# A change to a kernel

A Trainium2 kernel in raw Bass. Each change is traced through the code before it is run; then its result is given, and at the end why.

## The inputs

The reference program's inputs, by name, type and shape:

~~~text
L0_attn_x: float32 [4, 1024, 256]
L0_attn_w_qkv: float32 [6144, 256]
L0_attn_w_out: float32 [256, 2048]
L0_ffn_up_kernel: float32 [256, 1024]
L0_ffn_up_bias: float32 [1024]
L0_ffn_down_kernel: float32 [1024, 256]
L0_ffn_down_bias: float32 [256]
~~~

## The kernel

This version passes the check below. Parts that the changes do not touch are left out, as marked.

~~~python
import math
from contextlib import ExitStack
import numpy as np
import concourse.bass as bass
from concourse import mybir
F32 = mybir.dt.float32
F32R = mybir.dt.float32r
U32 = mybir.dt.uint32
ACT = mybir.ActivationFunctionType
ALU = mybir.AluOpType
AXX = mybir.AxisListType.X
BATCH, SEQ, DIM = 4, 1024, 256
HEADS, HEAD = 16, 128
FF = 1024
P = 128
TOK = BATCH * SEQ
TILES = TOK // P
BT = SEQ // P
CT = DIM // P
FT = FF // P
BLOCK = 32
SCALE = 1.0 / math.sqrt(HEAD)
EPS = 1e-5
HALF = SEQ // 2
PAIRS = BATCH * HEADS // 2
PAIRS_PER_SEQ = HEADS // 2
CHUNK = 2 * P
QUARTERS = SEQ // CHUNK
SEQ_CHUNKS = HEADS * QUARTERS
PAIR_GROUPS = 12
QUAD = 32
QUADS = P // QUAD
CHUNK_MOVES = 2 * QUADS
WCOLS = 6 * HEAD
MX_COLS = 2 * DIM * FF // P
ROUNDS = PAIRS // 2
SEQ_ROUNDS = PAIRS_PER_SEQ // 2
MX_STEP = MX_COLS // ROUNDS
LN_STEP = TILES // ROUNDS
MX_HALF = MX_COLS // 2
SPLIT = 2
def layer(nc, d):
    with ExitStack() as ctx:
        def sb(name, shape, dt=F32):
            return ctx.enter_context(nc.sbuf_tensor(name, shape, dt))
        def sem(name):
            return ctx.enter_context(nc.semaphore(name))
        def pb(name, shape):
            return ctx.enter_context(nc.psum_tensor(name, shape, F32))
        w_split = nc.dram_tensor("w_qkv_parts", [PAIRS_PER_SEQ, P, 2, CT, WCOLS], F32, kind="Internal").ap()
        wo_split = nc.dram_tensor("w_out_parts", [PAIRS_PER_SEQ, P, 2, 2, DIM], F32, kind="Internal").ap()
        ident = sb("ident", [P, P])
        cos = sb("cos", [P, SEQ])
# ... lines 54 to 65 left out
        p_hi = seq_parts[:, 3, 0].rearrange("p c s -> p (c s)")[:, 0:2 * SPLIT * CHUNK].rearrange(
            "p (s a j q) -> p s a j q", s=2, a=2 * QUADS, j=SPLIT)
        v_lo = seq_parts[:, 3, 1].rearrange("p c s -> p (c s)")[:, 0:4 * SPLIT * HEAD].rearrange(
            "p (b j d) -> p b j d", b=2, j=SPLIT)
        rope_a = sb("rope_a", [P, 2, HALF])
# ... lines 71 to 73 left out
        keys_first = sb("keys_first", [P, 2, 2 * QUADS, BT, QUAD], F32R)
# ... lines 75 to 107 left out
        slot_ps = pb("slot_ps", [P, 2, 512])
# ... lines 109 to 113 left out
        FIRST_BANKS = [w_ps[:, :], o_ps[:, :], s_ps[1][:, 0:512], s_ps[1][:, 512:1024], slot_ps[:, 0], slot_ps[:, 1],
# ... lines 115 to 118 left out
        PARTS = {"qk0": slice(0, 256), "qk1": slice(256, 512), "v": slice(512, 768)}
# ... lines 120 to 127 left out
        proj_ready = sem("proj_ready")
        rope_in = sem("rope_in")
        first_mult = sem("first_mult")
        first_sum = sem("first_sum")
        first_rotated_hi = sem("first_rotated_hi")
        rope_mult = sem("rope_mult")
        rope_sum = sem("rope_sum")
        rope_hi = sem("rope_hi")
        first_qk_dve = sem("first_qk_dve")
        qk_ready = sem("qk_ready")
        v_ready = sem("v_ready")
        v_lo_ready = sem("v_lo_ready")
        p_hi_ready = sem("p_hi_ready")
        p_lo_ready = sem("p_lo_ready")
        scores_ready = sem("scores_ready")
        max_ready = sem("max_ready")
        probs_ready = sem("probs_ready")
        blocks_turned = sem("blocks_turned")
        keys_moved = [sem(f"keys_moved{n}") for n in range(4)]
        o_ready = sem("o_ready")
# ... lines 148 to 189 left out
        GROUPS = {(2, 1): (0, "qk0", 0), (3, 1): (1, "qk0", 1), (4, 0): (2, "qk0", 2), (4, 1): (3, "v", 0),
                  (5, 0): (4, "qk0", 3), (6, 0): (5, "v", 1), (6, 1): (6, "qk1", 0), (7, 0): (7, "v", 2),
                  (7, 1): (8, "qk1", 1), (0, 0): (9, "qk1", 2), (0, 1): (10, "qk1", 3), (1, 0): (11, "v", 3)}
        FIRST_GROUPS = [(m, *g) for m, g in enumerate((("qk0", 0), ("qk0", 2), ("qk0", 1), ("qk0", 3), ("v", 0), ("v", 1),
                                                       ("qk1", 0), ("v", 2), ("qk1", 1)))]
        V_TILES = (1, 2, 0, 3)
        V_SPLIT = tuple(n for n in range(4) if V_TILES[n] < SPLIT // 2)
        USED = {"qk0": 5, "v": 12, "qk1": 11}
        LN_SLOT, MX_SLOT = (5, 1), (13, 1)
        MX_PARTS = {0: (2,), 2: (3,), 3: (4,), 6: (5,), 7: (6, 7), 8: (8, 9), 10: (10,), 11: (11,), 12: (12,), 15: (0, 1)}
        def group_at(k, slot, last):
            g = GROUPS.get((k % 8, slot))
            if g is None:
                return None
            ahead = k // 8 + (1 if k % 8 >= 2 else 0)
            if last and ahead > 1:
                return None
            return (*g, ahead)
        def qk_number(part, n):
            return n + (4 if part == "qk1" else 0)
        def qk_slot(part, n):
            return (0 if part == "qk0" else 1), 1 - n // 2, n % 2
        PEELED = 4
        def chunk_moves(i, k):
            return (i * 4 + k // 4 + 1) * (CHUNK_MOVES * 16)
        def steps(eng, step):
            for k in range(PEELED):
                step(0, k, True, False)
            with eng.Fori(0, ROUNDS - 1) as i:
                for k in range(PEELED, PEELED + 16):
                    if k < 16:
                        step(i, k, False, False)
                    else:
                        step(i + 1, k - 16, False, False)
            for k in range(PEELED, 18):
                step(ROUNDS - 1, k, False, True)
# ... lines 226 to 228 left out
            def rounds(i, splitting):
                for k in range(PEELED, PEELED + 16):
                    if k < 16:
                        step(i, k, False, False, splitting)
                    else:
                        step(i + 1, k - 16, False, False, splitting)
# ... lines 235 to 244 left out
        GROUPS_FF = TOK // HALF
        GT = HALF // P
        FIRST_HALVES = (slice(0, BT // 2), slice(BT // 2, BT))
        LN_COLS = slice(0, LN_STEP)
        def ln_tile(i):
            return (i * LN_STEP + BT) % TILES
        @block.sync
        def _(sp):
            def load_part(p, pw, part, first=False):
                if not first:
                    sp.wait_ge(w_ready[part], p * 16)
                sp.dma_start(w_raw[:, :, PARTS[part]], d["w_qkv"][pw][:, :, PARTS[part]]).then_inc(w_loaded[part], 16)
            def load_wo(p, pw, h, first=False):
                if not first:
                    sp.wait_ge(wo_ready[h], p * 16)
                sp.dma_start(wo_raw[:, h, :], d["w_out"][pw][:, h, :]).then_inc(wo_loaded[h], 16)
            def store_part(p, part):
                sp.wait_ge(w_ready[part], (p + 1) * 16)
                sp.dma_start(w_split[p][:, :, :, PARTS[part]],
                             w_parts[:, :, :, PARTS[part]].bitcast(F32)).then_inc(w_stored[part], 16)
            def store_wo(p, h):
                sp.wait_ge(wo_ready[h], (p + 1) * 16)
                sp.dma_start(wo_split[p][:, h], wo_parts[:, h].bitcast(F32)).then_inc(wo_stored[h], 16)
            def reload_part(p, part):
                sp.wait_ge(w_stored[part], PAIRS_PER_SEQ * 16)
                sp.wait_ge(proj_ready, (p - 1) * PAIR_GROUPS + USED[part])
                sp.dma_start(w_parts[:, :, :, PARTS[part]].bitcast(F32),
                             w_split[p % PAIRS_PER_SEQ][:, :, :, PARTS[part]]).then_inc(w_ready[part], 16)
            def reload_wo(p, h):
                sp.wait_ge(wo_stored[h], PAIRS_PER_SEQ * 16)
                sp.wait_ge(out_ready, p * 8 - (4 if h == 0 else 0))
                sp.dma_start(wo_parts[:, h].bitcast(F32), wo_split[p % PAIRS_PER_SEQ][:, h]).then_inc(wo_ready[h], 16)
            def load_x(b, half, part):
                cols, from_cols = slice(half * HALF, (half + 1) * HALF), bass.ds(b * SEQ + half * HALF, HALF)
                sp.dma_start(seq_parts[:, 0, part, :, cols].bitcast(F32), d["xnt"][part][:, :, from_cols]).then_inc(x_ready[half], 16)
            def load_y(b, c):
                sp.dma_start(y[:, 2 * c:2 * c + 2, :], d["x"][:, bass.ds(b * BT + 2 * c, 2), :]).then_inc(y_loaded[c], 16)
            def store_y(b, c):
                sp.wait_ge(y_added, b * SEQ_CHUNKS + (SEQ_CHUNKS - QUARTERS + 1 + c))
                sp.dma_start(d["y"][:, bass.ds(b * BT + 2 * c, 2), :], y[:, 2 * c:2 * c + 2, :]).then_inc(y_stored, 16)
            def load_ln(i):
                sp.dma_start(ln_x[:, :, :], d["x"][:, bass.ds(ln_tile(i), LN_STEP), :]).then_inc(ln_loaded, 16)
            def load_mx(i):
                sp.dma_start(mx_raw[:, :], d["mx_rows"][:, bass.ds(i * MX_STEP, MX_STEP)]).then_inc(mx_loaded, 16)
            def store_ln(i):
                sp.wait_ge(ln_lo_ready, i + 1)
                tok = bass.ds(ln_tile(i) * P, LN_STEP * P)
                sp.dma_start(d["xnt"][0][:, :, tok], ln_hi[:, :, :].bitcast(F32)).then_inc(ln_stored, 16)
                sp.dma_start(d["xnt"][1][:, :, tok], ln_lo[:, :, :].bitcast(F32)).then_inc(ln_stored, 16)
            def store_mx(i):
                sp.wait_ge(mx_copied, i + 1)
                sp.dma_start(d["mx"][:, bass.ds(i * MX_STEP, MX_STEP)], mx_turned[:, :]).then_inc(mx_stored, 16)
# ... lines 297 to 313 left out
            def move_tile(c, k, t):
                slot = k % 2
                sp.wait_ge(blocks_turned, c * 2 + t + 1)
                if t == 0 and c >= 2:
                    sp.wait_ge(o_ready, c - 1)
                for a in range(QUADS):
                    sp.dma_start(keys_first[:, slot, t * QUADS + a].rearrange("p j q -> p (j q)").bitcast(F32),
                                 turned_blocks[a * QUAD:(a + 1) * QUAD, slot, t].rearrange("p b j q -> p b (j q)")
                                 ).then_inc(keys_moved[k % 4], 16)
# ... lines 323 to 401 left out
            def load_seq(b):
                for part in range(2):
                    sp.dma_start(seq_parts[:, b % 3, part].bitcast(F32),
                                 d["xnt"][part][:, :, b * SEQ:(b + 1) * SEQ]).then_inc(seq_loaded[b], 16)
            def load_rows(g, n):
                sp.dma_start(y_in[:, n], d["y"][:, bass.ds(g * GT, GT), :]).then_inc(y_in_loaded[n], 16)
            def store_rows(g, n):
                sp.wait_ge(rows_ready, (g + 1) * 2)
                sp.dma_start(d["out"][:, bass.ds(g * GT, GT), :], y_out[:, n]).then_inc(out_stored[n], 16)
# ... lines 411 to 428 left out
        def rope_slot(p, m):
            if isinstance(p, int) and p == 0 and m in (2, 3):
                first_rows = turned_blocks[:, 1].rearrange("p t b j q -> p (t b j q)")[:, (m - 2) * SEQ:(m - 1) * SEQ]
                return first_rows[:, 0:HALF], first_rows[:, HALF:SEQ]
            return rope_a[:, m % 2, :], rope_b[:, m % 2, :]
        def by_remainder(a):
            return a.rearrange("p (j k b) -> p j b k", k=QUAD, b=QUADS)
        def as_remainders(a):
            return a.rearrange("p (j b k) -> p j b k", k=QUAD, b=QUADS)
        FIRST_ROTATED = 4
        FIRST_TAKEN = (0, 2, 1, 3)
        FIRST_PIECES = [(0, slice(0, HALF)), (2, slice(0, CHUNK)), (1, slice(0, HALF)), (2, slice(CHUNK, HALF)), (3, slice(0, HALF))]
        def first_piece(n):
            m, at = FIRST_PIECES[n]
            head, kind, half = qk_slot("qk0", m)
            cols = slice(half * HALF + at.start, half * HALF + at.stop)
            a, b = rope_slot(0, m)
            total, hi, lo = a[:, at], qk_hi[:, head, kind, cols], qk_lo[:, head, kind, cols]
            if kind == 1:
                total, hi, lo = by_remainder(total), as_remainders(hi), as_remainders(lo)
            return a[:, at], b[:, at], cols, total, hi, lo
        LN_OWN = 4
        @block.gpsimd
        def _(pool):
            def rotated_sum(p, part, n):
                m = qk_number(part, n)
                half = qk_slot(part, n)[2]
                cols = slice(half * HALF, (half + 1) * HALF)
                a, b = rope_a[:, m % 2, :], rope_b[:, m % 2, :]
                pool.wait_ge(rope_in, p * 8 + m + 1)
                nc.gpsimd.tensor_tensor(a, a, cos[:, cols], ALU.mult).then_inc(rope_mult, 1)
                nc.gpsimd.tensor_tensor(b, b, sin[:, cols], ALU.mult).then_inc(rope_mult, 1)
                pool.wait_ge(rope_mult, (p * 8 + m - FIRST_ROTATED) * 2 + 2)
                nc.gpsimd.tensor_tensor(a, a, b, ALU.add).then_inc(rope_sum, 1)
            def rotated_low(p, part, n):
                m = qk_number(part, n)
                head, kind, half = qk_slot(part, n)
                cols = slice(half * HALF, (half + 1) * HALF)
                pool.wait_ge(rope_hi, p * 8 + m - FIRST_ROTATED + 1)
                total, hi, lo = rope_a[:, m % 2, :], qk_hi[:, head, kind, cols], qk_lo[:, head, kind, cols]
                if kind == 1:
                    total, hi, lo = by_remainder(total), as_remainders(hi), as_remainders(lo)
                nc.gpsimd.tensor_tensor(lo, total, hi.bitcast(F32), ALU.subtract).then_inc(qk_ready, 1)
            def probs_low(c, k):
                slot = k % 2
                pool.wait_ge(p_hi_ready, c + 1)
                low = keys_first[:, slot, :, 0:SPLIT, :]
                nc.gpsimd.tensor_tensor(low, low.bitcast(F32), p_hi[:, slot, :, :, :].bitcast(F32),
                                        ALU.subtract).then_inc(p_lo_ready, 1)
            def w_low(p, part):
                cols = PARTS[part]
                pool.wait_ge(w_hi_ready[part], p + 1)
                nc.gpsimd.tensor_tensor(w_lo[:, :, cols], w_raw[:, :, cols], w_hi[:, :, cols].bitcast(F32),
                                        ALU.subtract).then_inc(w_ready[part], 16)
            def wo_low(p, h):
                pool.wait_ge(wo_hi_ready[h], p + 1)
                nc.gpsimd.tensor_tensor(wo_lo[:, h, :], wo_raw[:, h, :], wo_hi[:, h, :].bitcast(F32),
                                        ALU.subtract).then_inc(wo_ready[h], 16)
            def guess(n, at):
                pool.wait_ge(ln_var_ready, n + 1)
                nc.gpsimd.tensor_tensor(ln_guess[:, at], ln_var[:, at], minus_half[:, at], ALU.pow).then_inc(ln_guess_ready, 1)
            nc.gpsimd.memset(minus_half[:, :], -0.5).then_inc(half_ready, 1)
            pool.wait_ge(half_ready, 1)
            guess(0, FIRST_HALVES[0])
            guess(1, FIRST_HALVES[1])
            w_low(0, "v")
            w_low(0, "qk1")
            wo_low(0, 0)
            pool.wait_ge(const_loaded, 32)
            rotated_sum(0, "qk1", 0)
            def step(i, k, first, last, splitting):
# ... lines 500 to 502 left out
                        probs_low(c - 1, k - 1)
                    return
                k8 = k % 8
                p = i * 2 + k // 8
                more_pairs = not (last and k >= 8)
                more = splitting and not (isinstance(p, int) and p + 1 >= PAIRS_PER_SEQ)
                if not (first and k == 0):
                    probs_low(c - 1, k - 1)
                if k8 == 0:
                    rotated_low(p, "qk1", 0)
                    rotated_sum(p, "qk1", 1)
                    rotated_sum(p, "qk1", 2)
                if k8 == 1:
                    rotated_low(p, "qk1", 1)
                    rotated_low(p, "qk1", 2)
                    rotated_sum(p, "qk1", 3)
                if k8 == 2:
                    rotated_low(p, "qk1", 3)
                if k8 == 3 and more_pairs:
                    rotated_sum(p + 1, "qk0", 0)
                if k8 == 4 and more_pairs:
                    rotated_low(p + 1, "qk0", 0)
                    rotated_sum(p + 1, "qk0", 1)
                if k8 == 5 and more_pairs:
# ... lines 527 to 546 left out
            steps_splitting(pool, step)
            pool.wait_ge(bias_loaded, 32)
            with pool.Fori(0, GROUPS_FF // 2) as b:
                for n in range(2):
                    pool.wait_ge(y_in_loaded[n], (b + 1) * 16)
                    for t in range(GT):
                        ins = nc.gpsimd.tensor_tensor(y_in[:, n, t], y_in[:, n, t], down_bias[:, :], ALU.add)
                    ins.then_inc(y_biased, 1)
        @block.scalar
        def _(act):
            def w_high(p, part, first=False):
                cols = PARTS[part]
                act.wait_ge(w_loaded[part], (p + 1) * 16)
                if not first:
                    act.wait_ge(proj_ready, (p - 1) * 12 + USED[part])
                    act.wait_ge(w_stored[part], p * 16)
                nc.scalar.activation(w_hi[:, :, cols], w_raw[:, :, cols], ACT.Copy).then_inc(w_hi_ready[part], 1)
            def wo_high(p, h, first=False):
                act.wait_ge(wo_loaded[h], (p + 1) * 16)
                if not first:
                    act.wait_ge(out_ready, p * 8 - (4 if h == 0 else 0))
                    act.wait_ge(wo_stored[h], p * 16)
                nc.scalar.activation(wo_hi[:, h, :], wo_raw[:, h, :], ACT.Copy).then_inc(wo_hi_ready[h], 1)
            def take_group(p, place, part, n, parity, bank, first=False):
                act.wait_ge(proj_ready, p * 12 + place + 1)
                if part == "v":
                    at = 2 * V_TILES[n]
                    rows = v_hi[:, parity, at:at + 2, :] if n in V_SPLIT else v_rows[:, parity, at - SPLIT:at - SPLIT + 2, :]
                    nc.scalar.activation(rows, bank.rearrange("p (a b) -> p a b", a=2), ACT.Copy).then_inc(v_ready, 1)
                    return
                m = qk_number(part, n)
                if first and m == 4:
                    act.wait_ge(first_qk_dve, 1)
                elif first and m == 5:
                    act.wait_ge(first_qk_dve, 3)
                elif not (first and m < 4):
                    act.wait_ge(qk_ready, p * 8 + m - 1)
                scale = SCALE if n // 2 == 1 else 1.0
                a, b = rope_slot(p, m)
                h = HEAD // 2
                nc.scalar.activation(a, bank, ACT.Copy, scale=scale)
                nc.scalar.activation(b[0:h], bank[h:P], ACT.Copy, scale=scale)
                nc.scalar.activation(b[h:P], bank[0:h], ACT.Copy, scale=scale).then_inc(rope_in, 1)
            def rotated_high(p, part, n):
                m = qk_number(part, n)
                head, kind, half = qk_slot(part, n)
                act.wait_ge(rope_sum, p * 8 + m - FIRST_ROTATED + 1)
                total, hi = rope_a[:, m % 2, :], qk_hi[:, head, kind, half * HALF:(half + 1) * HALF]
                if kind == 1:
                    total, hi = by_remainder(total), as_remainders(hi)
                nc.scalar.activation(hi, total, ACT.Copy).then_inc(rope_hi, 1)
            def exponentials(t, k2, first=False):
                if not first:
                    act.wait_ge(blocks_turned, t - 3)
                act.wait_ge(max_ready, t + 1)
                col = k2 % 16
                nc.scalar.activation(probs[:, k2 % 4, :], s_ps[k2 % 2][:, :], ACT.Exp, bias=neg_max[:, col:col + 1],
                                     accum_out=row_sum[:, col:col + 1]).then_inc(probs_ready, 1)
            def probs_high(i, k):
                act.wait_ge(keys_moved[k % 4], chunk_moves(i, k))
                nc.scalar.activation(p_hi[:, k % 2], keys_first[:, k % 2, :, 0:SPLIT, :].bitcast(F32),
                                     ACT.Copy).then_inc(p_hi_ready, 1)
            def high_out(c, slot):
                act.wait_ge(o_ready, c + 1)
                nc.scalar.activation(o_hi[:, slot, :], o_ps[:, 0:CHUNK], ACT.Copy).then_inc(o_hi_ready, 1)
            def squares(n, x, at):
                act.wait_ge(ln_mean_ready, n + 1)
                for t in range(at.start, at.stop):
                    if t >= LN_STEP:
                        act.wait_ge(ln_sq_ready, t - LN_STEP + 1)
                    nc.scalar.activation(ln_xn[:, t % LN_STEP, :], x[:, t, :], ACT.Square, bias=ln_mean[:, t:t + 1],
                                         accum_out=ln_sq[:, t:t + 1]).then_inc(ln_sq_ready, 1)
            def mean(n, loaded):
                act.wait_ge(ln_loaded, loaded * 16)
                for t in range(LN_STEP):
                    ins = nc.scalar.activation(ln_xn[:, t, :], ln_x[:, t, :], ACT.Copy, scale=-1.0 / DIM,
                                               accum_out=ln_mean[:, t:t + 1])
                ins.then_inc(ln_mean_ready, 1)
            def normalise(n):
                act.wait_ge(ln_link, n * LN_OWN + 4)
                act.wait_ge(ln_sq_ready, (n - 2) * LN_STEP + BT + LN_STEP)
                for t in range(LN_STEP):
                    nc.scalar.activation(ln_xn[:, t, :], ln_x[:, t, :], ACT.Identity, bias=ln_mean[:, t:t + 1]).then_inc(ln_centred, 1)
                for t in range(LN_STEP):
                    act.wait_ge(ln_centred, (n - 2) * LN_STEP + t + 1)
                    ins = nc.scalar.activation(ln_xn[:, t, :], ln_xn[:, t, :], ACT.Identity, scale=ln_rstd[:, t:t + 1])
                ins.then_inc(ln_xn_ready, 1)
            def first_x_high(h):
                for c in range(CT):
                    act.wait_ge(first_turned, h * CT + c + 1)
                    cols = slice(h * HALF, (h + 1) * HALF)
                    nc.scalar.activation(x_hi[:, c, cols], s_ps[c][:, cols], ACT.Copy).then_inc(first_hi, 1)
            def first_take(m):
                place, part, n = FIRST_GROUPS[m]
                take_group(0, place, part, n, 0, FIRST_BANKS[m], True)
            def first_rotated_high(n):
                _, _, _, total, hi, _ = first_piece(n)
                act.wait_ge(first_sum, n + 1)
                nc.scalar.activation(hi, total, ACT.Copy).then_inc(first_rotated_hi, 1)
# ... lines 646 to 670 left out
            def step(i, k, first, last, splitting):
# ... lines 672 to 689 left out
                if k == 3 and not first:
                    act.wait_ge(ln_stored, i * 32)
                    act.wait_ge(mx_stored, i * 16)
                def take(slot, g):
                    take_group(i * 2 + g[3], *g[:3], g[3] % 2, slot_ps[:, slot])
                g_before = None if tail or (first and k == 0) else group_at(k - 1, 1, last)
                if g_before and k % 8 != 1:
                    take(1, g_before)
                if (k - 1, 1) == LN_SLOT:
                    act.wait_ge(ln_turned, i + 1)
                    nc.scalar.activation(ln_hi[:, :, :], slot_ps[:, 1].rearrange("p (a b) -> p a b", a=CT),
                                         ACT.Copy).then_inc(ln_hi_ready, 1)
                if (k - 1, 1) == MX_SLOT:
                    act.wait_ge(mx_turned_ready, i + 1)
                    nc.scalar.activation(mx_turned[:, :], slot_ps[:, 1, 0:MX_STEP], ACT.Copy).then_inc(mx_copied, 1)
                if not tail:
                    if k == 1:
                        mean(i + 2, i + 1)
                    if k == 2:
                        squares(i + 2, ln_x, LN_COLS)
                    if k == 5:
                        normalise(i + 2)
                    if not (last and k == 15):
                        exponentials(t + 2, 2 * k + 2, first and k == 0)
                    if k % 8 == 2:
                        rotated_high(p, "qk1", 3)
                    g = group_at(k, 0, last)
                    if g:
                        take(0, g)
                    if k % 8 == 1:
                        rotated_high(p, "qk1", 2)
                    if k % 8 == 1 and g_before:
# ... lines 722 to 738 left out
            def gelu(g, f, first):
                act.wait_ge(up_ready, g * FT + f + 1)
                if not (first and f < 2):
                    act.wait_ge(g_lo_ready, g * FT + f - 1)
                nc.scalar.activation(g_full[:, f % 2, :], up_ps[f % 2], ACT.Gelu_apprx_tanh,
                                     bias=up_bias[:, f:f + 1]).then_inc(gelu_ready, 1)
# ... lines 745 to 747 left out
                gelu(0, f, True)
            with act.Fori(1, GROUPS_FF) as g:
                for f in range(FT):
                    gelu(g, f, False)
        @block.vector
        def _(dve):
            def row_max(t, k2):
                dve.wait_ge(scores_ready, t + 1)
                nc.vector.tensor_reduce(neg_max[:, k2 % 16:k2 % 16 + 1], s_ps[k2 % 2][:, :], AXX, ALU.max,
                                        negate=True).then_inc(max_ready, 1)
            def turn(i, k, n, first):
                if n == 0 and not (first and k < 2):
                    dve.wait_ge(keys_moved[(k - 2) % 4], chunk_moves(i, k - 2))
                if n == 0 and first and k == 1:
                    dve.wait_ge(qk_ready, 4)
                dve.wait_ge(probs_ready, (i * 16 + k) * 2 + n + 1)
                nc.vector.transpose(turned_blocks[:, k % 2, n].rearrange("p b j q -> p j b q"),
                                    probs[:, (2 * k + n) % 4, :].rearrange("p (j b q) -> p j b q", b=QUADS, q=QUAD)
                                    ).then_inc(blocks_turned, 1)
            def invert(c, k2):
                dve.wait_ge(probs_ready, c * 2 + 2)
                at = slice(k2 % 16, k2 % 16 + 2)
                nc.vector.reciprocal(inv_sum[:, at], row_sum[:, at]).then_inc(inv_ready, 1)
            def v_low(p, parity, n, bank):
                at = 2 * V_TILES[n]
                dve.wait_ge(v_ready, p * 4 + n + 1)
                nc.vector.tensor_tensor(v_lo[:, parity, at:at + 2, :], bank.rearrange("p (a b) -> p a b", a=2),
                                        v_hi[:, parity, at:at + 2, :].bitcast(F32), ALU.subtract).then_inc(v_lo_ready, 1)
            def low_out(c, slot):
                dve.wait_ge(o_hi_ready, c + 1)
                nc.vector.tensor_tensor(o_lo[:, slot, :], o_ps[:, 0:CHUNK], o_hi[:, slot, :].bitcast(F32),
                                        ALU.subtract).then_inc(o_lo_ready, 1)
            def add_out(c, k, b):
                dve.wait_ge(out_ready, c + 1)
                dve.wait_ge(inv_ready, c + 1)
                dve.wait_ge(y_loaded[k % 4], (b + 1) * 16)
                for n in range(2):
                    col = (2 * k + n) % 16
                    rows = y[:, 2 * (k % 4) + n, :]
                    last = nc.vector.scalar_tensor_tensor(rows, w_ps[:, n * DIM:(n + 1) * DIM], inv_sum[:, col:col + 1],
                                                          rows, ALU.mult, ALU.add)
                last.then_inc(y_added, 1)
            def mean(n, x, at):
                nc.vector.tensor_reduce(ln_mean[:, at], x[:, at, :], AXX, ALU.add).then_inc(ln_sum_ready, 1)
                dve.wait_ge(ln_sum_ready, n + 1)
                nc.vector.tensor_scalar(ln_mean[:, at], ln_mean[:, at], -1.0 / DIM, None, ALU.mult).then_inc(ln_mean_ready, 1)
            def variance(at, squares_before):
                dve.wait_ge(ln_sq_ready, squares_before + at.stop - at.start)
                nc.vector.tensor_scalar(ln_var[:, at], ln_sq[:, at], 1.0 / DIM, EPS, ALU.mult,
                                        ALU.add).then_inc(ln_var_ready, 1)
            def newton(n, at):
                dve.wait_ge(ln_guess_ready, n + 1)
                nc.vector.tensor_tensor(ln_step[:, at], ln_guess[:, at], ln_guess[:, at], ALU.mult).then_inc(ln_link, 1)
                dve.wait_ge(ln_link, n * LN_OWN + 1)
                nc.vector.tensor_tensor(ln_step[:, at], ln_step[:, at], ln_var[:, at], ALU.mult).then_inc(ln_link, 1)
                dve.wait_ge(ln_link, n * LN_OWN + 2)
                nc.vector.tensor_scalar(ln_step[:, at], ln_step[:, at], -0.5, 1.5, ALU.mult, ALU.add).then_inc(ln_link, 1)
                dve.wait_ge(ln_link, n * LN_OWN + 3)
                nc.vector.tensor_tensor(ln_rstd[:, at], ln_guess[:, at], ln_step[:, at], ALU.mult).then_inc(ln_link, 1)
            def normalise(n, x, out, at):
                dve.wait_ge(ln_link, n * LN_OWN + 4)
                for t in range(at.start, at.stop):
                    last = nc.vector.tensor_scalar(out[:, t, :], x[:, t, :], ln_mean[:, t:t + 1], ln_rstd[:, t:t + 1],
                                                   ALU.add, ALU.mult)
                last.then_inc(ln_xn_ready, 1)
            blocks = lambda a: a[:, :].rearrange("p (a b) -> p a b", b=BLOCK)
            wide = lambda a: a[:, :].rearrange("p (a o) -> p a o", o=1).to_broadcast([P, MX_STEP // BLOCK, BLOCK])
            MX_OWN = 17
            def quantise(i, part):
                def link(n, ins):
                    ins.then_inc(mx_link, 1)
                    dve.wait_ge(mx_link, i * MX_OWN + n)
# ... lines 820 to 859 left out
            def first_mean(h):
                dve.wait_ge(y_loaded[2 * h], 16)
                dve.wait_ge(y_loaded[2 * h + 1], 16)
                mean(h, y, FIRST_HALVES[h])
            def first_x_low(h):
                for c in range(CT):
                    dve.wait_ge(first_hi, h * CT + c + 1)
                    cols = slice(h * HALF, (h + 1) * HALF)
                    nc.vector.tensor_tensor(x_lo[:, c, cols], s_ps[c][:, cols], x_hi[:, c, cols].bitcast(F32),
                                            ALU.subtract).then_inc(x_ready[h], 16)
            def rotated_first_sum(n):
                a, b, cols, _, _, _ = first_piece(n)
                dve.wait_ge(rope_in, FIRST_TAKEN.index(FIRST_PIECES[n][0]) + 1)
                nc.vector.tensor_tensor(a, a, cos[:, cols], ALU.mult).then_inc(first_mult, 1)
                nc.vector.tensor_tensor(b, b, sin[:, cols], ALU.mult).then_inc(first_mult, 1)
                dve.wait_ge(first_mult, 2 * n + 2)
                nc.vector.tensor_tensor(a, a, b, ALU.add).then_inc(first_sum, 1)
            def rotated_first_low(n):
                _, _, _, total, hi, lo = first_piece(n)
                dve.wait_ge(first_rotated_hi, n + 1)
                ins = nc.vector.tensor_tensor(lo, total, hi.bitcast(F32), ALU.subtract)
                if n < 4:
                    ins.then_inc(first_qk_dve, 1)
                else:
                    ins.then_inc(qk_ready, 4)
            first_mean(0)
            variance(FIRST_HALVES[0], 0)
# ... lines 887 to 892 left out
            nc.vector.tensor_tensor(w_lo[:, :, cols], w_raw[:, :, cols], w_hi[:, :, cols].bitcast(F32),
                                    ALU.subtract).then_inc(w_ready["qk0"], 16)
            first_x_low(0)
            newton(1, FIRST_HALVES[1])
# ... lines 897 to 915 left out
            def step(i, k, first, last):
# ... lines 917 to 921 left out
                    turn(i, k, 1, first)
                if has_out:
                    low_out(c - 2, k % 2)
                g = None if tail or (first and k == 0) else group_at(k - 1, 1, last)
                if g and g[1] == "v" and g[2] in V_SPLIT:
                    v_low(i * 2 + g[3], g[3] % 2, g[2], slot_ps[:, 1])
                if (k - 1, 1) == LN_SLOT:
                    dve.wait_ge(ln_hi_ready, i + 1)
                    nc.vector.tensor_tensor(ln_lo[:, :, :], slot_ps[:, 1].rearrange("p (a b) -> p a b", a=CT),
                                            ln_hi[:, :, :].bitcast(F32), ALU.subtract).then_inc(ln_lo_ready, 1)
                if not tail and not (last and k == 15):
                    row_max(t + 2, 2 * k + 2)
                if k == 2:
                    variance(LN_COLS, i * LN_STEP + BT)
                if not tail and not (last and k == 15):
                    row_max(t + 3, 2 * k + 3)
                g = None if tail else group_at(k, 0, last)
                if g and g[1] == "v" and g[2] in V_SPLIT:
                    v_low(i * 2 + g[3], g[3] % 2, g[2], slot_ps[:, 0])
                if has_out:
                    invert(c - 2, 2 * k - 4)
                    add_out(c - 2, (k - 2) % 16, (i // 4) if k >= 2 else ((i - 1) // 4))
                if not tail and not (last and k == 15):
                    turn(i, k + 1, 0, first)
                if k == 4:
                    newton(i + 2, LN_COLS)
# ... lines 948 to 956 left out
            def split_gelu(g, f, first):
                dve.wait_ge(gelu_ready, g * FT + f + 1)
                if not (first and f < 4):
                    dve.wait_ge(down_ready, g * FT + f - 3)
                nc.vector.tensor_copy(g_hi[:, f % 4, :], g_full[:, f % 2, :]).then_inc(g_hi_ready, 1)
                dve.wait_ge(g_hi_ready, g * FT + f + 1)
                nc.vector.tensor_tensor(g_lo[:, f % 4, :], g_full[:, f % 2, :], g_hi[:, f % 4, :].bitcast(F32),
                                        ALU.subtract).then_inc(g_lo_ready, 1)
            def sum_rows(g, n, h, rounds):
                if h == 0:
                    dve.wait_ge(y_stored, BATCH * QUARTERS * 16)
                    dve.wait_ge(down_ready, g * FT + FT)
                    dve.wait_ge(y_biased, g + 1)
                    if not (isinstance(rounds, int) and rounds == 0):
                        dve.wait_ge(out_stored[n], rounds * 16)
                rows = slice(2 * h, 2 * h + 2)
                nc.vector.tensor_tensor(y_out[:, n, rows], y_ps[n][:, rows], y_in[:, n, rows], ALU.add).then_inc(rows_ready, 1)
            def group(b, n):
                g, first = b * 2 + n, isinstance(b, int) and b == 0 and n == 0
                for f in range(FT):
                    split_gelu(g, f, first)
                    if f in (1, 2) and not first:
                        sum_rows(g - 1, 1 - n, f - 1, b if n == 1 else b - 1)
# ... lines 980 to 988 left out
        def _(pe):
            def chain(out, terms, inc=None):
                for n, (w, m) in enumerate(terms):
                    ins = nc.tensor.matmul(out, w, m, start=(n == 0), stop=(n == len(terms) - 1))
                if inc is not None:
                    ins.then_inc(inc, 1)
            def project(part, n, bank):
                if part == "v":
                    cols = PARTS["v"]
# ... lines 998 to 1012 left out
            def bank_free(i, k, slot, first, last):
                for kk in (k - 1, k - 2, k - 3):
# ... lines 1015 to 1023 left out
                    if g:
                        p = i * 2 + g[3] - (2 if kk < 0 else 0)
                        if g[1] == "v" and g[2] in V_SPLIT:
                            pe.wait_ge(v_lo_ready, p * len(V_SPLIT) + V_SPLIT.index(g[2]) + 1)
                        elif g[1] == "v":
                            pe.wait_ge(v_ready, p * 4 + g[2] + 1)
                        else:
                            pe.wait_ge(rope_in, p * 8 + qk_number(g[1], g[2]) + 1)
                        return
            def scores(k2, p, tile_ready):
                head = (k2 // 8) % 2
                if tile_ready:
                    pe.wait_ge(qk_ready, p * 8 + 4 * (head + 1))
                tile = (k2 % 8) * P
                q_hi, q_lo = qk_hi[:, head, 0, tile:tile + P], qk_lo[:, head, 0, tile:tile + P]
                for h in range(2):
                    keys = slice(h * HALF, (h + 1) * HALF)
                    k_hi, k_lo = qk_hi[:, head, 1, keys], qk_lo[:, head, 1, keys]
                    chain(s_ps[k2 % 2][:, keys], ((q_hi, k_hi), (q_hi, k_lo), (q_lo, k_hi)),
                          scores_ready if h == 1 else None)
            def values(i, k, first):
# ... lines 1045 to 1048 left out
                if k % 8 == 0:
                    pe.wait_ge(v_ready, p * 4 + 3)
                    pe.wait_ge(v_lo_ready, (p + 1) * len(V_SPLIT))
                parity, head, slot = (k // 8) % 2, (k // 4) % 2, k % 2
                cols = slice(head * HEAD, (head + 1) * HEAD)
                out = o_ps[:, 0:CHUNK]
                pe.wait_ge(p_hi_ready, c + 1)
                for kt in range(SPLIT):
                    nc.tensor.matmul(out, v_hi[:, parity, kt, cols], p_hi[:, slot, :, kt, :], start=(kt == 0), stop=False)
                    nc.tensor.matmul(out, v_lo[:, parity, kt, cols], p_hi[:, slot, :, kt, :], start=False, stop=False)
                pe.wait_ge(p_lo_ready, c + 1)
                for kt in range(SPLIT):
                    nc.tensor.matmul(out, v_hi[:, parity, kt, cols], keys_first[:, slot, :, kt, :], start=False, stop=False)
                if k % 8 == 0:
                    pe.wait_ge(v_ready, p * 4 + 4)
                for kt in range(SPLIT, BT):
                    last = nc.tensor.matmul(out, v_rows[:, parity, kt - SPLIT, cols], keys_first[:, slot, :, kt, :].bitcast(F32),
                                            start=False, stop=(kt == BT - 1))
                last.then_inc(o_ready, 1)
            def output(c, k, p, first):
# ... lines 1069 to 1072 left out
                else:
                    pe.wait_ge(v_lo_ready, len(V_SPLIT))
                if k % 4 == 0:
                    pe.wait_ge(wo_ready[head], (p + 1) * 16)
# ... lines 1077 to 1099 left out
            def down(b, n, f):
                pe.wait_ge(g_lo_ready, (b * 2 + n) * FT + f + 1)
                if f == 0 and b > 0:
                    pe.wait_ge(rows_ready, (b * 2 + n - 1) * 2)
                for t in range(GT):
                    for m, part in enumerate((g_hi, g_lo)):
                        ins = nc.tensor.matmul(y_ps[n][:, t, :], part[:, f % 4, t * P:(t + 1) * P], down_blocks[:, :, f, :],
                                               start=(f == 0 and m == 0 and t % 2 == 0),
                                               stop=(f == FT - 1 and m == 1 and t % 2 == 1))
                ins.then_inc(down_ready, 1)
            pe.wait_ge(ident_loaded, 16)
            xn_first = probs[:, 0:2, :].rearrange("p a (b c) -> p (a b) c", c=DIM)
            def first_transposes(h):
                pe.wait_ge(ln_xn_ready, h + 1)
                for c in range(CT):
                    for j in range(4):
                        at = h * HALF + j * P
                        ins = nc.tensor.transpose(s_ps[c][:, at:at + P], xn_first[:, h * 4 + j, c * P:(c + 1) * P], ident[:, :])
                    ins.then_inc(first_turned, 1)
            def first_project(m):
                _, part, n = FIRST_GROUPS[m]
                project(part, n, FIRST_BANKS[m])
# ... lines 1122 to 1132 left out
            first_project(5)
            pe.wait_ge(w_ready["qk1"], 16)
            pe.wait_ge(rope_in, 2)
            first_project(6)
            pe.wait_ge(first_qk_dve, 3)
            scores(0, 0, False)
            pe.wait_ge(rope_in, 4)
            scores(1, 0, False)
            first_project(7)
            pe.wait_ge(v_ready, 2)
            first_project(8)
            pe.wait_ge(first_qk_dve, 4)
            def step(i, k, first, last):
# ... lines 1146 to 1148 left out
                def next_scores(n):
                    if last and k == 15:
                        return
                    k2 = 2 * k + 2 + n
                    pe.wait_ge(probs_ready, t + n + 1)
                    scores(k2, i * 2 + k2 // 16, k2 % 8 == 0 or (first and k2 == 4))
                def slot(n):
# ... lines 1156 to 1171 left out
                    g = group_at(k, n, last)
                    if not g:
                        return
                    place, part, num, ahead = g
                    if first and k == 0:
                        if n == 0:
                            pe.wait_ge(v_ready, 1)
                        else:
                            pe.wait_ge(rope_in, 6)
                    else:
                        bank_free(i, k, n, first, last)
                    if num == 0:
                        pe.wait_ge(w_ready[part], (i * 2 + ahead + 1) * 16)
                    if place < 2 and ahead == 2:
                        pe.wait_ge(x_ready[place], ((i + 1) // 4 + 1) * 32)
                    project(part, num, bank)
                if tail:
# ... lines 1189 to 1200 left out
            def group(b, n, final):
                for f in range(FT):
                    if f < FT - 2:
                        up(b, n, f + 2)
                    elif n == 0:
                        up(b, 1, f + 2 - FT)
                    elif not final:
                        up(b + 1, 0, f + 2 - FT)
                    down(b, n, f)
            pe.wait_ge(mx_w_loaded[1], 48)
            pe.wait_ge(probs_ready, TOK * HEADS // P)
            pe.wait_ge(rope_in, PAIRS * 8)
            pe.wait_ge(v_ready, PAIRS * 4)
            pe.wait_ge(mx_copied, ROUNDS)
            for b in range(BATCH):
# ... lines 1216 to 1219 left out
def _rope_tables():
    inv = (np.float32(1.0) / np.power(np.float32(10000.0), np.arange(0, HEAD, 2, dtype=np.float32) / np.float32(HEAD))).astype(np.float32)
    angle = (np.arange(SEQ, dtype=np.float32)[None, :] * inv[:, None]).astype(np.float32)
    cos, sin = np.cos(angle.astype(np.float64)), np.sin(angle.astype(np.float64))
    return np.concatenate([cos, cos]).astype(np.float32), np.concatenate([-sin, sin]).astype(np.float32)
def build(nc, ins, outs):
    d = dict(ins)
    d["xnt"] = nc.dram_tensor("xnt_parts", [2, P, CT, TOK], F32, kind="Internal").ap()
    d["mx"] = nc.dram_tensor("mx_blocks", [P, MX_COLS], F32, kind="Internal").ap()
    d["y"] = nc.dram_tensor("x_plus_attention", [P, TILES, DIM], F32, kind="Internal").ap()
    d["out"] = outs["out"].rearrange("(t p) c -> p t c", p=P)
    d["x"] = ins["x"].rearrange("(t p) c -> p t c", p=P)
    layer(nc, d)
def kernel(L0_attn_x, L0_attn_w_qkv, L0_attn_w_out, L0_ffn_up_kernel, L0_ffn_up_bias, L0_ffn_down_kernel, L0_ffn_down_bias):
    import concourse.bacc as bacc
    from concourse.bass_utils import run_bass_kernel_spmd
    A = np.ascontiguousarray
    cos, sin = _rope_tables()
    w = np.asarray(L0_attn_w_qkv).reshape(3, HEADS // 2, 2, HEAD, CT, P)
    cols = [w[0, :, 0], w[1, :, 0], w[0, :, 1], w[1, :, 1], w[2, :, 0], w[2, :, 1]]
# ... lines 1240 to 1253 left out
    ins = {n: nc.dram_tensor(f"in_{n}", a.shape, mybir.dt.from_np(a.dtype), kind="ExternalInput").ap() for n, a in arrays.items()}
    outs = {"out": nc.dram_tensor("out_dram", (TOK, DIM), F32, kind="ExternalOutput").ap()}
# ... lines 1256 to 1259 left out
~~~

## The check

Each version is built for the chip and then run in the instruction-level simulator with its race detector on. The run must end, and the outputs must be finite and agree with the reference within bounds. A version can fail by a data race, a semaphore race, a deadlock, NaN or inf, wrong values, a read of memory that it has not written, or a refusal by the build. The simulator fills memory that was never written with NaN and refuses most reads of bytes that still belong to an earlier tile.

## Change 1, to the kernel above

~~~diff
--- before.py
+++ after.py
@@ -38,7 +38,7 @@
 MX_STEP = MX_COLS // ROUNDS
 LN_STEP = TILES // ROUNDS
 MX_HALF = MX_COLS // 2
-SPLIT = 2
+FRONT_TILES, SPLIT = 2, 4
 def layer(nc, d):
     with ExitStack() as ctx:
         def sb(name, shape, dt=F32):
@@ -131,6 +131,7 @@
         first_sum = sem("first_sum")
         first_rotated_hi = sem("first_rotated_hi")
         rope_mult = sem("rope_mult")
+        rope_product = sem("rope_product")
         rope_sum = sem("rope_sum")
         rope_hi = sem("rope_hi")
         first_qk_dve = sem("first_qk_dve")
@@ -138,7 +139,8 @@
         v_ready = sem("v_ready")
         v_lo_ready = sem("v_lo_ready")
         p_hi_ready = sem("p_hi_ready")
-        p_lo_ready = sem("p_lo_ready")
+        p_lo_front = sem("p_lo_front")
+        p_lo_back = sem("p_lo_back")
         scores_ready = sem("scores_ready")
         max_ready = sem("max_ready")
         probs_ready = sem("probs_ready")
@@ -194,6 +196,8 @@
                                                        ("qk1", 0), ("v", 2), ("qk1", 1)))]
         V_TILES = (1, 2, 0, 3)
         V_SPLIT = tuple(n for n in range(4) if V_TILES[n] < SPLIT // 2)
+        FRONT, BACK = slice(0, FRONT_TILES), slice(FRONT_TILES, SPLIT)
+        FROM_BANK = (6, 7)
         USED = {"qk0": 5, "v": 12, "qk1": 11}
         LN_SLOT, MX_SLOT = (5, 1), (13, 1)
         MX_PARTS = {0: (2,), 2: (3,), 3: (4,), 6: (5,), 7: (6, 7), 8: (8, 9), 10: (10,), 11: (11,), 12: (12,), 15: (0, 1)}
@@ -450,15 +454,20 @@
         LN_OWN = 4
         @block.gpsimd
         def _(pool):
+            def rope_mults(p, m):
+                return p * (16 - len(FROM_BANK)) + ((m - FIRST_ROTATED) * 2 + 2 - sum(f <= m for f in FROM_BANK))
             def rotated_sum(p, part, n):
                 m = qk_number(part, n)
                 half = qk_slot(part, n)[2]
                 cols = slice(half * HALF, (half + 1) * HALF)
                 a, b = rope_a[:, m % 2, :], rope_b[:, m % 2, :]
                 pool.wait_ge(rope_in, p * 8 + m + 1)
-                nc.gpsimd.tensor_tensor(a, a, cos[:, cols], ALU.mult).then_inc(rope_mult, 1)
+                if m in FROM_BANK:
+                    pool.wait_ge(rope_product, p * len(FROM_BANK) + FROM_BANK.index(m) + 1)
+                else:
+                    nc.gpsimd.tensor_tensor(a, a, cos[:, cols], ALU.mult).then_inc(rope_mult, 1)
                 nc.gpsimd.tensor_tensor(b, b, sin[:, cols], ALU.mult).then_inc(rope_mult, 1)
-                pool.wait_ge(rope_mult, (p * 8 + m - FIRST_ROTATED) * 2 + 2)
+                pool.wait_ge(rope_mult, rope_mults(p, m))
                 nc.gpsimd.tensor_tensor(a, a, b, ALU.add).then_inc(rope_sum, 1)
             def rotated_low(p, part, n):
                 m = qk_number(part, n)
@@ -472,9 +481,12 @@
             def probs_low(c, k):
                 slot = k % 2
                 pool.wait_ge(p_hi_ready, c + 1)
-                low = keys_first[:, slot, :, 0:SPLIT, :]
-                nc.gpsimd.tensor_tensor(low, low.bitcast(F32), p_hi[:, slot, :, :, :].bitcast(F32),
-                                        ALU.subtract).then_inc(p_lo_ready, 1)
+                low = keys_first[:, slot, :, FRONT, :]
+                nc.gpsimd.tensor_tensor(low, low.bitcast(F32), p_hi[:, slot, :, FRONT, :].bitcast(F32),
+                                        ALU.subtract).then_inc(p_lo_front, 1)
+                low = keys_first[:, slot, :, BACK, :]
+                nc.gpsimd.tensor_tensor(low, low.bitcast(F32), p_hi[:, slot, :, BACK, :].bitcast(F32),
+                                        ALU.subtract).then_inc(p_lo_back, 1)
             def w_low(p, part):
                 cols = PARTS[part]
                 pool.wait_ge(w_hi_ready[part], p + 1)
@@ -506,6 +518,8 @@
                 p = i * 2 + k // 8
                 more_pairs = not (last and k >= 8)
                 more = splitting and not (isinstance(p, int) and p + 1 >= PAIRS_PER_SEQ)
+                if k8 == 2:
+                    rotated_low(p, "qk1", 3)
                 if not (first and k == 0):
                     probs_low(c - 1, k - 1)
                 if k8 == 0:
@@ -516,8 +530,6 @@
                     rotated_low(p, "qk1", 1)
                     rotated_low(p, "qk1", 2)
                     rotated_sum(p, "qk1", 3)
-                if k8 == 2:
-                    rotated_low(p, "qk1", 3)
                 if k8 == 3 and more_pairs:
                     rotated_sum(p + 1, "qk0", 0)
                 if k8 == 4 and more_pairs:
@@ -571,8 +583,9 @@
                 act.wait_ge(proj_ready, p * 12 + place + 1)
                 if part == "v":
                     at = 2 * V_TILES[n]
+                    tiles = bank.rearrange("p (a b) -> p a b", a=2)
                     rows = v_hi[:, parity, at:at + 2, :] if n in V_SPLIT else v_rows[:, parity, at - SPLIT:at - SPLIT + 2, :]
-                    nc.scalar.activation(rows, bank.rearrange("p (a b) -> p a b", a=2), ACT.Copy).then_inc(v_ready, 1)
+                    nc.scalar.activation(rows, tiles, ACT.Copy).then_inc(v_ready, 1)
                     return
                 m = qk_number(part, n)
                 if first and m == 4:
@@ -584,7 +597,8 @@
                 scale = SCALE if n // 2 == 1 else 1.0
                 a, b = rope_slot(p, m)
                 h = HEAD // 2
-                nc.scalar.activation(a, bank, ACT.Copy, scale=scale)
+                if m not in FROM_BANK:
+                    nc.scalar.activation(a, bank, ACT.Copy, scale=scale)
                 nc.scalar.activation(b[0:h], bank[h:P], ACT.Copy, scale=scale)
                 nc.scalar.activation(b[h:P], bank[0:h], ACT.Copy, scale=scale).then_inc(rope_in, 1)
             def rotated_high(p, part, n):
@@ -703,6 +717,8 @@
                     act.wait_ge(mx_turned_ready, i + 1)
                     nc.scalar.activation(mx_turned[:, :], slot_ps[:, 1, 0:MX_STEP], ACT.Copy).then_inc(mx_copied, 1)
                 if not tail:
+                    if k % 8 == 2:
+                        rotated_high(p, "qk1", 3)
                     if k == 1:
                         mean(i + 2, i + 1)
                     if k == 2:
@@ -711,8 +727,6 @@
                         normalise(i + 2)
                     if not (last and k == 15):
                         exponentials(t + 2, 2 * k + 2, first and k == 0)
-                    if k % 8 == 2:
-                        rotated_high(p, "qk1", 3)
                     g = group_at(k, 0, last)
                     if g:
                         take(0, g)
@@ -751,6 +765,13 @@
                     gelu(g, f, False)
         @block.vector
         def _(dve):
+            def rotated_product(p, part, n, place, bank):
+                m = qk_number(part, n)
+                half = qk_slot(part, n)[2]
+                dve.wait_ge(proj_ready, p * PAIR_GROUPS + place + 1)
+                dve.wait_ge(qk_ready, p * 8 + m - 1)
+                nc.vector.scalar_tensor_tensor(rope_a[:, m % 2, :], bank, SCALE if n // 2 == 1 else 1.0,
+                                               cos[:, half * HALF:(half + 1) * HALF], ALU.mult, ALU.mult).then_inc(rope_product, 1)
             def row_max(t, k2):
                 dve.wait_ge(scores_ready, t + 1)
                 nc.vector.tensor_reduce(neg_max[:, k2 % 16:k2 % 16 + 1], s_ps[k2 % 2][:, :], AXX, ALU.max,
@@ -925,6 +946,8 @@
                 g = None if tail or (first and k == 0) else group_at(k - 1, 1, last)
                 if g and g[1] == "v" and g[2] in V_SPLIT:
                     v_low(i * 2 + g[3], g[3] % 2, g[2], slot_ps[:, 1])
+                if g and g[1] != "v" and qk_number(g[1], g[2]) in FROM_BANK:
+                    rotated_product(i * 2 + g[3], g[1], g[2], g[0], slot_ps[:, 1])
                 if (k - 1, 1) == LN_SLOT:
                     dve.wait_ge(ln_hi_ready, i + 1)
                     nc.vector.tensor_tensor(ln_lo[:, :, :], slot_ps[:, 1].rearrange("p (a b) -> p a b", a=CT),
@@ -938,6 +961,8 @@
                 g = None if tail else group_at(k, 0, last)
                 if g and g[1] == "v" and g[2] in V_SPLIT:
                     v_low(i * 2 + g[3], g[3] % 2, g[2], slot_ps[:, 0])
+                if g and g[1] != "v" and qk_number(g[1], g[2]) in FROM_BANK:
+                    rotated_product(i * 2 + g[3], g[1], g[2], g[0], slot_ps[:, 0])
                 if has_out:
                     invert(c - 2, 2 * k - 4)
                     add_out(c - 2, (k - 2) % 16, (i // 4) if k >= 2 else ((i - 1) // 4))
@@ -1028,7 +1053,10 @@
                         elif g[1] == "v":
                             pe.wait_ge(v_ready, p * 4 + g[2] + 1)
                         else:
-                            pe.wait_ge(rope_in, p * 8 + qk_number(g[1], g[2]) + 1)
+                            m = qk_number(g[1], g[2])
+                            pe.wait_ge(rope_in, p * 8 + m + 1)
+                            if m in FROM_BANK:
+                                pe.wait_ge(rope_product, p * len(FROM_BANK) + FROM_BANK.index(m) + 1)
                         return
             def scores(k2, p, tile_ready):
                 head = (k2 // 8) % 2
@@ -1056,7 +1084,8 @@
                 for kt in range(SPLIT):
                     nc.tensor.matmul(out, v_hi[:, parity, kt, cols], p_hi[:, slot, :, kt, :], start=(kt == 0), stop=False)
                     nc.tensor.matmul(out, v_lo[:, parity, kt, cols], p_hi[:, slot, :, kt, :], start=False, stop=False)
-                pe.wait_ge(p_lo_ready, c + 1)
+                pe.wait_ge(p_lo_front, c + 1)
+                pe.wait_ge(p_lo_back, c + 1)
                 for kt in range(SPLIT):
                     nc.tensor.matmul(out, v_hi[:, parity, kt, cols], keys_first[:, slot, :, kt, :], start=False, stop=False)
                 if k % 8 == 0:
@@ -1175,7 +1204,7 @@
                     place, part, num, ahead = g
                     if first and k == 0:
                         if n == 0:
-                            pe.wait_ge(v_ready, 1)
+                            pe.wait_ge(v_lo_ready, 1)
                         else:
                             pe.wait_ge(rope_in, 6)
                     else:
~~~

### Trace

1. The diff in order.
 - `FRONT_TILES, SPLIT = 2, 4` resizes `p_hi`, `v_lo` and `V_SPLIT`, and moves the `v_hi`/`v_rows` boundary.
 - New semaphores `rope_product`, `p_lo_front` and `p_lo_back`; the last two replace `p_lo_ready`.
 - New names `FRONT`, `BACK` and `FROM_BANK = (6, 7)`.
 - GpSimd: `rope_mults`; for m 6 and 7 the cosine product becomes a wait on `rope_product`. `probs_low` is split in two. `rotated_low(p, "qk1", 3)` moves ahead of `probs_low`.
 - ScalarE: m 6 and 7 no longer copy the bank into `rope_a`. `rotated_high(p, "qk1", 3)` moves ahead of `mean`, `squares` and `exponentials`. `tiles` is only a rename.
 - VectorE: `rotated_product` reads the projection bank and writes `rope_a`, called for slot 1 of k-1 and slot 0 of k.
 - TensorE: `bank_free` adds a wait on `rope_product`; `values` waits on both low halves; the first slot 0 waits `v_lo_ready` instead of `v_ready`.

2. Do the wider views fit? `seq_parts[:, 3, 0]` flattened over c and s is indexed to `2 * SPLIT * CHUNK` = 2048 columns. CT * SEQ is 2 * 1024 = 2048, the width that `load_x` and `load_seq` use. `v_lo` takes 4 * 4 * 128 = 2048, so d = 2048 / (2 * 4) = 256, which matches `at:at + 2` rows of 256. Both fit exactly. Other tenants of `seq_parts[:, 3]`, if any, are left out.

3. V tiles. `V_TILES = (1, 2, 0, 3)` and the test `< 2` give `V_SPLIT = (0, 2)`. n=0 writes `v_hi` tiles 2:4 and n=2 writes 0:2; n=1 writes `v_rows` 0:2 and n=3 writes 2:4. `values` waits `v_ready` p*4+3 (n 0, 1, 2) and `v_lo_ready` (p+1)*2 before the split tiles, and p*4+4 before `range(4, 8)`. Every tile read has its writer waited for. The increments of `v_lo_ready` fall at (4,1), taken by VectorE in step 5, then (7,0), so p*2+1 and p*2+2 match `V_SPLIT.index`. The prologue's `v_low` calls are left out.

4. Is the first-slot wait right? `FIRST_BANKS[4]` is `slot_ps[:, 0]` and `FIRST_GROUPS[4]` is v0, now read by ScalarE and then by `v_low`. `v_low` waits `v_ready`, so `v_lo_ready` at 1 covers both reads, provided the unseen prologue runs v0 first.

5. `rope_mult` counts. Pair 0: m=4 gives 2, m=5 gives 4, m=6 gives 6-1 = 5, m=7 gives 8-2 = 6. The increments are 2, 2, 1, 1, summing to 6. Pair 1, m=0: 14 - 6 = 8, and two more increments make 8. Pair 1, m=7: 14 + 6 = 20; from 6, twelve from m 0..5 and two more make 20. Pair 2, m=0: 28 - 6 = 22. All exact.

6. `rope_product` counts. The groups are (0,0), which is m=6, and (0,1), which is m=7. At k=0 `ahead` is 0; at k=8 it is 1. VectorE takes m=6 in steps 0 and 8 and m=7 in steps 1 and 9. Values for pair 0 are 1 and 2; for pair 1, 3 and 4; for pair 31, 63 and 64. Only VectorE increments it, so no other increment can meet the wait.

7. Could `rotated_product` overwrite `rope_a[:, m % 2]` too early? It waits `qk_ready` p*8+m-1. For m=6, pair 0, that is 5, the low part of m=4, the last reader of slot 0. The high read came before, because `rotated_low` waits `rope_hi`. Ordered. GpSimd's add waits both `rope_product` and `rope_mult`, so its two inputs are complete.

8. Operands of `scalar_tensor_tensor`: one PSUM input (`bank`), one SBUF input (`cos`), an immediate, and output in SBUF. The Trainium skill's PSUM page permits a VectorE instruction one tensor input from PSUM, so the instruction is legal.

9. Split `probs_low`: FRONT is tiles 0:2 and BACK 2:4, disjoint and covering 0:4. TensorE waits both at c+1 before reading `keys_first` tiles 0..3, so every low part is in place.

10. Is a cycle possible in step 1? VectorE's m=7 product sits before `row_max(t + 2)` and waits `qk_ready` p*8+6, the low part of m=5, which GpSimd issues after `probs_low(c - 1, k - 1)`. That needs `probs_high` on ScalarE for the previous chunk. If ScalarE issued that only after `exponentials(t + 2)`, which needs this `row_max`, the engines would lock. The place of `probs_high` is in the left-out lines of the ScalarE `step`. The turns it needs, `turn(0, 0, 0)` and `turn(0, 0, 1)`, precede on VectorE, so an early place works. This stays undecided on the printed lines.

11. The moved m=7 high and low in step 2: ScalarE waits `rope_sum` for m=7, issued by GpSimd at the end of step 1 after ScalarE's step-1 take and VectorE's step-1 product. Neither needs anything from step 2. No cycle.

12. PSUM reuse by TensorE. At k=1 slot 0 follows m=6, and `bank_free` waits `rope_in` p*8+7 and `rope_product` p*2+1, covering both readers. For the last pair's m=7 no group follows at (10,1), but head 1's scores at k2=24 wait `qk_ready` p*8+8, which follows that product. Writes are ordered after both reads.

13. What orders the two readers with each other? For m=6, ScalarE runs `act.wait_ge(proj_ready, ...)` and `act.wait_ge(qk_ready, p * 8 + m - 1)`, then `nc.scalar.activation(b[0:h], bank[h:P], ...)` and `nc.scalar.activation(b[h:P], bank[0:h], ...)`. VectorE runs `dve.wait_ge(proj_ready, ...)` and `dve.wait_ge(qk_ready, p * 8 + m - 1)`, then reads all 128 partitions of the same `slot_ps[:, 0]`. The thresholds are identical: `proj_ready` 10 and `qk_ready` 5 for pair 0.

14. Does anything else separate them? ScalarE does not wait `rope_product` before its reads, and VectorE does not wait `rope_in`. `rope_in` for m=6 is incremented after ScalarE's reads and consumed by GpSimd and TensorE; `rope_product` is consumed by GpSimd and TensorE. VectorE reaches the product after `row_max(t + 3)`, and ScalarE reaches its take after `exponentials(t + 2)`; neither position implies the other's read. Both are released by one `qk_ready` increment, so an overlap is quite possible. For m=7 the same pair meets in `slot_ps[:, 1]` during step 1.

15. Does a read beside a read matter? The Trainium skill's PSUM page says two engines on one bank and quadrant at once collide, ScalarE and VectorE reads included, with no arbitration and wrong data for colliding readers. The printed older pairs are ordered: `v_low` after `v_ready`, `low_out` after `o_hi_ready`, the LN read after `ln_hi_ready`, `exponentials` after `max_ready`. The new pair is the printed exception. Whether the race detector counts two reads is not settled by the code.

16. Weighing. Counts, shapes, operands and buffer reuse close. The possible cycle of step 10 rests on unseen lines. The clear fault is the unordered pair of reads of one PSUM bank by ScalarE and VectorE in steps 13 and 14, met first at m=6 of pair 0. The forecast is a bank conflict, reported as a race, with real doubt because both accesses are reads.

Verdict before the run: it fails with a data race (chance of passing: 45 in 100).

### Result

The version failed with a data race.

~~~text
PsumBankConflict: PSUM bank conflict (core 0): Activation READ(slot_ps) and the earlier DVE READ(slot_ps) both use PSUM bank 4, partitions 64-95, and nothing orders them: the earlier instruction is DVE instruction #56 and engine Activation is only synchronized with DVE instructions through #54.
Prior Instruction I-6812 : DVE TensorScalarPtr wait:S[qk_ready]>=5 out=[dt.float32@rope_a_set:[[1024, 128], [1, 512]]] in=[dt.float32@slot_ps_set:[[1024, 128], [1, 512]], 0.08838834764831843, dt.float32@cos_set:[[1024, 128], [1, 512]]] op0=AluOpType.mult reverse0=False op1=AluOpType.mult reverse1=False apply_transpose=False is_tensor_scalar_addr=False is_scalar_tensor_tensor=True is_tensor_tensor_scan=False negate_second_output=False  update:S[rope_product]++1
Current Instruction I-4741 : ACT Activation wait:S[qk_ready]>=5 out=[dt.float32@rope_b_set:[[1024, 64], [1, 512]]] in=[dt.float32@slot_ps_set+65536:[[1024, 64], [1, 512]], 0, 0.08838834764831843, 0] func=ActivationFunctionType.Copy 
~~~

## Trying a fix

Steps 13 and 14: bank 4 is `slot_ps[:, 0]`; VectorE's #56 is m=6's product and ScalarE's read `bank[h:P]`, both released by `qk_ready` 5. The reads need an order: m=6 ScalarE first, like `v_low`; m=7 product first, since it precedes the `row_max` that `exponentials` awaits.

~~~diff
--- before.py
+++ after.py
@@ -598,4 +598,6 @@
                 a, b = rope_slot(p, m)
                 h = HEAD // 2
+                if m == FROM_BANK[1]:
+                    act.wait_ge(rope_product, (p + 1) * len(FROM_BANK))
                 if m not in FROM_BANK:
                     nc.scalar.activation(a, bank, ACT.Copy, scale=scale)
@@ -769,4 +771,6 @@
                 m = qk_number(part, n)
                 half = qk_slot(part, n)[2]
+                if m == FROM_BANK[0]:
+                    dve.wait_ge(rope_in, p * 8 + m + 1)
                 dve.wait_ge(proj_ready, p * PAIR_GROUPS + place + 1)
                 dve.wait_ge(qk_ready, p * 8 + m - 1)
~~~

`rope_in` 7 follows both ScalarE reads of m=6, and `rope_product` 2 precedes those of m=7; later pairs add 8 and 2. The m=6 wait stands where `v_low` already waits for a slot 0 take. For m=7 the take likely follows `exponentials`, so no cycle is added. Left-out users of `seq_parts[:, 3]` or prologue lines could still hide a second fault, but passing is more likely. Chance of passing: 77 in 100.

The patched version passed the check.

The run confirms that ordering m=6's two readers cures the fault; the patched version was not run on a chip. The m=7 hunk was not tested alone. If the left-out take follows `exponentials(t + 2)`, as the forecast guessed, that order already stood and the new wait is spare. VectorE's m=6 product, and the work queued behind it, now wait for ScalarE's take.

## Why change 1 failed

The message reports two unordered reads of one bank, and the Trainium skill's PSUM page gives the rule: a ScalarE read and a VectorE read of one bank and quadrant at once collide, and colliding readers mostly get wrong data. Before the change, the printed lines had only ScalarE read the query and key banks here. On a chip the results would be at risk whenever the reads overlap; this kernel was not run on one.

The trace in hindsight. Steps 13 and 14 decided it for m=6. The result settles the doubt of step 15, since the checker does count two reads of one bank. Step 14's last sentence is doubtful: VectorE's m=7 product precedes the `row_max(t + 2)` that `exponentials(t + 2)` awaits, and ScalarE's m=7 take likely follows that, on a left-out line. The failing run did not settle step 10. The patched version keeps the m=7 product ahead of `row_max(t + 2)` and ran to its end, so the suspected cycle does not exist there. Step 4 also rested on left-out prologue lines, and the passing run supports it. Step 6's last reason is too strong: VectorE's m=7 increment may come before TensorE's wait for m=6, and it is safe because it follows the increment that the wait counts.

To carry over. When a change gives a second engine its own read of a PSUM bank, check that one read is ordered after the other, by a direct wait or by a chain of waits: a release by the same semaphore value does not order them, and on trn2 even two reads of one bank and quadrant collide when they overlap.
